# A change to a kernel

A Trainium2 kernel in raw Bass. Each change is traced through the code before it is run; then its result is given, and at the end why.

## The inputs

From the reference program:

~~~python
kernel_name = 'mk_decoder_preln_d4_seqx_r8_66ca7a'
~~~

The reference program's inputs, by name, type and shape:

~~~text
x: float32 [1, 1024, 128]
ctx_1024: float32 [1, 6404, 128]
mask_SxS_bc0: bool [1024, 1024]
mask_BxSxS2_if1: int32 [1, 1024, 6404]
mask_BxS2_bk0: bool [1, 6404]
mask_BxS2_if0: int32 [1, 6404]
L0_attn_Wq: float32 [128, 128]
L0_attn_Wk: float32 [32, 128]
L0_attn_Wv: float32 [32, 128]
L0_attn_Wp: float32 [128, 128]
L0_attn_q_gain: float32 [16]
L0_xattn_Wq: float32 [128, 128]
L0_xattn_Wk: float32 [128, 128]
L0_xattn_Wv: float32 [128, 128]
L0_xattn_hist_W: float32 [128, 256]
L0_xattn_hist_b: float32 [256]
L0_xattn_hist_ln_g: float32 [256]
L0_xattn_hist_ln_b: float32 [256]
L0_xattn_ctx_W1: float32 [256, 64]
L0_xattn_ctx_b1: float32 [64]
L0_xattn_ctx_W2: float32 [64, 1]
L0_xattn_ctx_b2: float32 [1]
L0_xattn_kg_W1: float32 [256, 128]
L0_xattn_kg_b1: float32 [128]
L0_xattn_kg_ln_g: float32 [128]
L0_xattn_kg_ln_b: float32 [128]
L0_xattn_kg_W2: float32 [128, 144]
L0_xattn_kg_b2: float32 [144]
L0_xattn_proj_W: float32 [128, 128]
L0_xattn_proj_b: float32 [128]
L0_ffn_Wg: float32 [128, 8]
L0_ffn_W1: float32 [8, 128, 256]
L0_ffn_W2: float32 [8, 256, 128]
L1_attn_time_decay: float32 [128]
L1_attn_time_first: float32 [128]
L1_attn_time_mix_k: float32 [1, 1, 128]
L1_attn_time_mix_v: float32 [1, 1, 128]
L1_attn_time_mix_r: float32 [1, 1, 128]
L1_attn_W_key: float32 [128, 128]
L1_attn_W_value: float32 [128, 128]
L1_attn_W_receptance: float32 [128, 128]
L1_attn_W_output: float32 [128, 128]
L1_xattn_Wq: float32 [128, 128]
L1_xattn_Wk: float32 [128, 128]
L1_xattn_Wv: float32 [128, 128]
L1_xattn_Wo: float32 [128, 128]
L1_xattn_bo: float32 [128]
L1_ffn_W1: float32 [128, 512]
L1_ffn_b1: float32 [512]
L1_ffn_W2: float32 [512, 128]
L1_ffn_b2: float32 [128]
L2_attn_w_qkv: float32 [384, 128]
L2_attn_w_out: float32 [128, 128]
L2_attn_b_out: float32 [128]
L2_attn_proj: float32 [8, 16, 128]
L2_xattn_q_w: float32 [128, 128]
L2_xattn_q_b: float32 [128]
L2_xattn_kv_w: float32 [128, 256]
L2_xattn_kv_b: float32 [256]
L2_xattn_proj_w: float32 [128, 128]
L2_xattn_proj_b: float32 [128]
L2_ffn_gate_w: bfloat16 [32, 128]
L2_ffn_bias: float32 [32]
L2_ffn_W1: bfloat16 [32, 128, 64]
L2_ffn_W3: bfloat16 [32, 128, 64]
L2_ffn_W2: bfloat16 [32, 64, 128]
L2_ffn_sw1: bfloat16 [64, 128]
L2_ffn_sw3: bfloat16 [64, 128]
L2_ffn_sw2: bfloat16 [128, 64]
L3_attn_Wq: float32 [4, 128, 128]
L3_attn_Wk: float32 [4, 128, 128]
L3_attn_Wv: float32 [4, 128, 128]
L3_attn_Wg: float32 [4, 128, 128]
L3_attn_Wo: float32 [4, 128, 128]
L3_attn_W1: float32 [4, 128, 256]
L3_attn_W2: float32 [4, 256, 128]
L3_attn_ln_scale: float32 [128]
L3_attn_ln_bias: float32 [128]
L3_attn_gn_scale: float32 [4, 128]
L3_attn_gn_bias: float32 [4, 128]
L3_xattn_Wk: float32 [128, 128]
L3_xattn_bk: float32 [128]
L3_xattn_Wv: float32 [128, 128]
L3_xattn_bv: float32 [128]
L3_xattn_Wq: float32 [128, 128]
L3_xattn_bq: float32 [128]
L3_xattn_Woff: float32 [80, 128]
L3_xattn_boff: float32 [80]
L3_xattn_Wo: float32 [128, 128]
L3_xattn_bo: float32 [128]
L3_ffn_W1: float32 [8, 128, 512]
L3_ffn_b1: float32 [8, 512]
L3_ffn_W2: float32 [8, 512, 128]
L3_ffn_b2: float32 [8, 128]
~~~

## The kernel

This version passes the check below. Parts that the changes do not touch are left out, as marked.

~~~python
from contextlib import ExitStack
import concourse.bass as bass
from concourse import mybir
P = 128
T = 1024
NT = T // P
D = 128
H = 16
HD = D // H
S = 6404
KT = (S + P - 1) // P
SP = KT * P
BANK = 512
# ... lines 14 to 28 left out
    def step(self, ins):
        ins.then_inc(self.sem, 1)
        self.n += 1
        self.eng.wait_ge(self.sem, self.base + self.n)
# ... lines 33 to 58 left out
def bc(ap, shape):
    while ap.ndim < len(shape):
        ap = ap.unsqueeze(ap.ndim)
    return ap.to_broadcast(list(shape))
def mid(ap, n):
    return ap.unsqueeze(1).to_broadcast([ap.shape[0], n, ap.shape[1]])
# ... lines 65 to 139 left out
        both = s.sb("both", [P, NT, 2])
# ... lines 141 to 273 left out
def experts(k, E, F, w1, w2, func, gate=None, b1=None, b2=None):
    nc = k.nc
    FC = F // P
    with Stage(nc) as s:
        hid = s.sb("hid", [P, 2, FC, T])
# ... lines 279 to 284 left out
        def _(pe):
# ... lines 286 to 294 left out
            def down_product(e):
# ... lines 296 to 298 left out
                for t in range(NT):
# ... lines 300 to 302 left out
                    for c in range(FC):
                        last = nc.tensor.matmul(out, hid[:, e % 2, c, t * P:(t + 1) * P], w2(e, c),
# ... lines 305 to 313 left out
        def _(act):
            for n in range(E * FC):
# ... lines 316 to 320 left out
                nc.scalar.activation(hid[:, e % 2, c, :],
# ... lines 322 to 336 left out
def relu_ffn(k):
    dr = k.dram
    F = 512
    FC = F // P
# ... lines 341 to 355 left out
def choice_ffn(k):
    nc, dr = k.nc, k.dram
    E, F = 8, 256
    FC = F // P
# ... lines 360 to 534 left out
def linear_attention(k):
    nc, dr = k.nc, k.dram
    HH, HW = 8, 16
    with Stage(nc) as s:
        wrows = s.sb("wrows", [HW, 2 * HH, D])
        proj = s.sb("proj", [HW, HH, D])
# ... lines 541 to 544 left out
        normalise(k, loads=[(wrows[:], dr["L2_attn_w_qkv"][0:2 * D].rearrange("(h j) i -> j h i", j=HW)),
                 (vrows[:], dr["L2_attn_w_qkv"][2 * D:3 * D]),
                 (proj[:], dr["L2_attn_proj"].rearrange("h j f -> j h f")),
                 (same[:], dr["c_same32"]), (b_out[:], row(k, "L2_attn_b_out", D))])
        folded = s.sb("folded", [P, 2 * HH, D])
        with Stage(nc) as g:
# ... lines 551 to 554 left out
            def _(pe):
                for i in range(2 * HH):
                    last = nc.tensor.matmul(k.ps[:, i // 4, (i % 4) * P:(i % 4 + 1) * P], wrows[:, i, :],
                                            proj[:, i % HH, :], start=True, stop=True)
# ... lines 559 to 573 left out
        with Stage(nc) as g:
# ... lines 575 to 580 left out
            qk = g.sem("qk")
# ... lines 582 to 590 left out
            def _(pe):
                def both(h):
# ... lines 593 to 596 left out
                    last.then_inc(qk, 1)
# ... lines 598 to 628 left out
            def _(dve):
# ... lines 630 to 634 left out
                def negative(h):
                    dve.wait_ge(qk, h + 1)
# ... lines 637 to 677 left out
def routed_ffn(k):
    nc, dr = k.nc, k.dram
    E, F, TOP = 32, 64, 4
    PLACES = 2 * (2 * 256) * TOP // E
    PAIRS = E // 2
    with Stage(nc) as s:
# ... lines 684 to 688 left out
        with Stage(nc) as g:
            raw = g.sb("raw", [P, 3, E * F], BF16)
            before = g.sb("before", [P, P])
            bias = g.sb("bias", [P, E])
            normalise(k, loads=[(raw[:, 0, :].rearrange("p (e f) -> p e f", e=E), dr["L2_ffn_W1"].rearrange("e d f -> d e f")),
                     (raw[:, 1, :].rearrange("p (e f) -> p e f", e=E), dr["L2_ffn_W3"].rearrange("e d f -> d e f")),
                     (raw[:, 2, :].rearrange("p (e d) -> p e d", d=D), dr["L2_ffn_W2"].rearrange("(q b) i d -> (b i) q d", b=2)),
# ... lines 696 to 715 left out
            def _(pool):
                nc.gpsimd.tensor_copy(wa[:].rearrange("p e f -> p (e f)"), raw[:, 0, :]).then_inc(wide, 1)
                nc.gpsimd.tensor_copy(wb[:].rearrange("p e f -> p (e f)"), raw[:, 1, :]).then_inc(wide, 1)
                nc.gpsimd.tensor_copy(wc[:].rearrange("p e f -> p (e f)"), raw[:, 2, :]).then_inc(wide, 1)
# ... lines 720 to 769 left out
        with Stage(nc) as g:
            act_a = g.sb("act_a", [P, 2, T])
            hid = g.sb("hid", [P, 2, T])
# ... lines 773 to 776 left out
            silu = g.sem("silu")
# ... lines 778 to 783 left out
            def _(pe):
                def up_products(q):
                    m = P if q < PAIRS else F
                    if q >= 1:
                        pe.wait_ge(silu, q)
# ... lines 789 to 805 left out
                def down_product(q):
                    pe.wait_ge(hid_ready, q + 1)
                    for t in range(NT):
                        m = P if q < PAIRS else F
                        w = wc[:, q, :] if q < PAIRS else k.wT["L2_ffn_sw2"][:]
                        last = nc.tensor.matmul(k.ps[:, 6 + t // 4, (t % 4) * P:(t % 4 + 1) * P],
                                                hid[0:m, q % 2, t * P:(t + 1) * P], w, start=(q == 0 and t % 4 == 0), stop=(q == PAIRS),
# ... lines 813 to 820 left out
            def _(act):
                for q in range(PAIRS + 1):
# ... lines 823 to 826 left out
                    nc.scalar.activation(act_a[0:m, q % 2, :], flat[0][0:m], ACT.Silu).then_inc(silu, 1)
            @block.vector
            def _(dve):
                for q in range(PAIRS + 1):
                    m = P if q < PAIRS else F
                    dve.wait_ge(silu, q + 1)
# ... lines 833 to 835 left out
                    one = nc.vector.tensor_tensor(hid[0:m, q % 2, :], flat[1][0:m], act_a[0:m, q % 2, :], ALU.mult)
                    if q < PAIRS:
# ... lines 838 to 840 left out
                        one = nc.vector.tensor_tensor(hid[:, q % 2, :], flat[2], hid[:, q % 2, :], ALU.mult)
# ... lines 842 to 914 left out
def context_sides(k, ctxT, wk, wv, bk, bv):
    nc = k.nc
    groups = [range(a, min(a + 4, KT)) for a in range(0, KT, 4)]
    with Stage(nc) as s:
# ... lines 919 to 961 left out
        def _(dve):
            dve.wait_ge(ones_set, 1)
            for g, ts in enumerate(groups):
# ... lines 965 to 977 left out
                else:
                    both = bv.rearrange("p (h d) -> p h d", d=HD).unsqueeze(1).to_broadcast([P, len(ts), H, HD])
# ... lines 980 to 1065 left out
def cross(k, q, out, mask8=None, maskT=None):
    nc = k.nc
    half = pieces()
# ... lines 1069 to 1079 left out
    with Stage(nc) as s:
# ... lines 1081 to 1120 left out
        def _(sp):
            sp.dma_start(fold[:], k.dram["c_fold"]).then_inc(fold_loaded, 16)
            for p in range(PAIRS):
# ... lines 1124 to 1128 left out
                for a in range(2):
# ... lines 1130 to 1133 left out
                    if p < 2:
                        sp.dma_start(kturned[a * SLOT + ONE:a * SLOT + ONE + 1, par, :].rearrange("p (t n) -> p t n", n=P),
                                     k.ends_dram.unsqueeze(0)).then_inc(ends_loaded[par], 16)
# ... lines 1137 to 1335 left out
def masked_attention(k):
    nc, dr = k.nc, k.dram
    with Stage(nc) as s:
# ... lines 1339 to 1346 left out
        with Stage(nc) as g:
            raw = g.sb("raw", [P, 3, S], I32)
# ... lines 1349 to 1358 left out
            def _(sp):
                for t in range(NT):
                    if t >= 3:
                        sp.wait_ge(kept, t - 1)
                    sp.dma_start(raw[:, t % 3, :], dr["mask_BxSxS2_if1"][0, t * P:(t + 1) * P]).then_inc(loaded[t % 3], 16)
            @block.scalar
            def _(act):
                for t in range(NT):
# ... lines 1367 to 1369 left out
                    nc.scalar.activation(scrap[:], raw[:, t % 3, :], ACT.Abs, accum_out=seen[:, t:t + 1]).then_inc(summed, 1)
            @block.vector
            def _(dve):
                o = InOrder(dve, order)
                nc.vector.memset(mask8[:, :, S:SP], 0.0).then_inc(kept, 1)
                for t in range(NT):
# ... lines 1376 to 1378 left out
                    nc.vector.tensor_scalar(mask8[:, t, 0:S].bitcast(mybir.dt.uint8), raw[:, t % 3, :], 0.0, byte[:, t:t + 1],
# ... lines 1380 to 1786 left out
def ternary_attention(k):
# ... lines 1788 to 1792 left out
    with Stage(nc) as s:
# ... lines 1794 to 1851 left out
        with Stage(nc) as g:
# ... lines 1853 to 1857 left out
            t2 = g.sb("t2", [P, NT, H, HD // 2])
# ... lines 1859 to 1874 left out
            def _(dve):
# ... lines 1876 to 1893 left out
                for src, heads, at, fac in ((q[:], H, 0, var[:, :, 0:H]), (kk, KVH, D, var[:, :, H:H + KVH])):
# ... lines 1895 to 1897 left out
                    cos, sin = (table[:, a].unsqueeze(2).to_broadcast([P, NT, heads, half]) for a in range(2))
                    x1, x2 = src4[:, :, :, 0:half], src4[:, :, :, half:HD]
                    u1, u2 = t1[:, :, 0:heads], t2[:, :, 0:heads]
# ... lines 1901 to 1906 left out
                    o.step(nc.vector.tensor_tensor(dst4, dst4, fac.unsqueeze(3).to_broadcast([P, NT, heads, HD]), ALU.mult))
# ... lines 1908 to 1930 left out
def context_kernels(k, kern, beside):
    nc, dr = k.nc, k.dram
    C, F = 2 * D, 64
    n = "L0_xattn_"
    with Stage(nc) as s:
# ... lines 1936 to 2010 left out
        with Stage(nc) as g:
            ehT = g.sb("ehT", [P, 2, SP])
            hid = g.sb("hid", [F, 2, BANK])
# ... lines 2014 to 2029 left out
            def _(pe):
# ... lines 2031 to 2050 left out
                def narrow(i):
                    lo, hi = chunks[i]
                    pe.wait_ge(hid_ready, i + 1)
                    for t in range(lo // P, hi // P):
                        last = nc.tensor.matmul(k.ps[:, 7, t:t + 1], hid[:, i % 2, t * P - lo:(t + 1) * P - lo], w2[:], start=True, stop=True)
# ... lines 2056 to 2066 left out
            def _(act):
                for p in range(len(parts) + 2):
# ... lines 2069 to 2077 left out
                    for i in of_part(p - 1):
# ... lines 2079 to 2082 left out
                        nc.scalar.activation(hid[:, i % 2, 0:hi - lo], k.ps[0:F, 4 + i % 3, 0:hi - lo], ACT.Gelu, bias=b1[:, 0:1]).then_inc(hid_ready, 1)
# ... lines 2084 to 2199 left out
def convolved_attention(k):
    nc, dr = k.nc, k.dram
    n = "L0_xattn_"
    with Stage(nc) as s:
# ... lines 2204 to 2219 left out
        with Stage(nc) as g:
# ... lines 2221 to 2240 left out
            def _(dve):
                o = InOrder(dve, order)
                for i, (src, parts) in enumerate(((qT, qparts), (kT, kparts))):
                    dve.wait_ge(product, i + 1)
                    made = k.ps[:, 2 * i:2 * i + 2, :].rearrange("p a b -> p (a b)")
                    if i == 0:
                        nc.vector.memset(flat[:, 0:1], 0.0).then_inc(order, 1)
                        nc.vector.memset(flat[:, T + 1:WINDOWS * WINDOW + 2], 0.0).then_inc(order, 1)
                        nc.vector.tensor_scalar(flat[:, 1:T + 1], made, HD ** -0.5, None, ALU.mult).then_inc(order, 1)
# ... lines 2250 to 2254 left out
                    else:
                        o.step(nc.vector.tensor_copy(kT[:], made))
# ... lines 2257 to 2272 left out
        def load_stacks(sp):
            for i, (stack, wide, use) in enumerate(((qstack, QW, (0, 1, 2, 0, 1, 0)), (kstack, T, (0, 0, 0, 1, 1, 2)))):
                sp.wait_ge(stored[i], 16)
                for slot, part in enumerate(use):
                    for odd in range(2):
                        first = 64 * odd + slot * HD
                        sp.dma_start(stack[first:first + HD],
                                     k.parts_dram[i, part, :, 0:wide].rearrange("(h o d) t -> o d h t", o=2, d=HD)[odd]).then_inc(loaded, 16)
# ... lines 2281 to 2304 left out
def planes(k, qstack, kstack, v, kern, shifts, out, loaded):
# ... lines 2306 to 2309 left out
    with Stage(nc) as s:
# ... lines 2311 to 2367 left out
        def score_at(pe, u, i):
# ... lines 2369 to 2373 left out
            for odd in range(2):
                own = 64 * odd
                last = nc.tensor.matmul(k.ps[:, 4 + odd, :], qstack[own:own + ONE, 2 * g + pair, win * P:(win + 1) * P],
# ... lines 2377 to 2514 left out
        def _(dve):
# ... lines 2516 to 2550 left out
            nc.vector.memset(plane[:], 0.0).then_inc(cleared, 1)
            nc.vector.memset(keep[:], 0).then_inc(cleared, 1)
            nc.vector.memset(lose[:], 0).then_inc(cleared, 1)
            nc.vector.memset(k.ps[:, 7, :], 0.0).then_inc(cleared, 1)
            dve.wait_ge(cleared, 4)
            by_row = kern[:].rearrange("p (h a c) -> p h a c", a=3, c=3)
            for a in range(3):
                weight = by_row[:, :, a, :].unsqueeze(3).to_broadcast([P, H, 3, ROWS_IN])
                place = shifts[:, a, :].unsqueeze(1).unsqueeze(1).to_broadcast([P, H, 3, ROWS_IN])
                o.step(nc.vector.tensor_tensor(spread[:] if a else bands[:], weight, place, ALU.mult))
                if a:
                    last = nc.vector.tensor_tensor(bands[:], bands[:], spread[:], ALU.add)
                    if a == 1:
                        o.step(last)
            last.then_inc(bands_ready, 1)
            for i in range(4):
                keep_some(0, i)
            keep_some(1, 0)
            for u in range(U + 3):
                if u >= 3:
                    finish(u - 3)
                if u < U:
                    keep_mixed(u, 0)
                if u + 1 < U:
                    for i in range(1, 4):
                        keep_some(u + 1, i)
                if u < U:
                    keep_mixed(u, 1)
                    place_top(u)
                if u + 2 < U:
                    keep_some(u + 2, 0)
class Tally:
    def __init__(self):
        self.at = {}
    def add(self, *name):
        assert name not in self.at
        self.at[name] = len(self.at) + 1
    def __call__(self, *name):
        return self.at[name]
CHUNK = 4
CHUNKS_OF_T = NT // CHUNK
LAYERS, RH, RW, RF = 4, 8, 16, 256
HASHED, HASH_F = 8, 512
NEAR = 5
HN = H * NEAR
LINE = 4 * HD
def last_steps():
    out = [("chain", c) for c in range(CHUNKS_OF_T)] + [("post", t) for t in range(CHUNK)]
    for half in range(CHUNKS_OF_T):
        out.append(("prepare", half))
        for e in range(HASHED):
            out.append(("expert", (half, e)))
            if half == 0 and e % 2 == 1:
                out.append(("post", CHUNK + e // 2))
        out.append(("finish", half))
    return out
def last_tallies():
    by_pe, by_act, by_dve = Tally(), Tally(), Tally()
    for kind, n in last_steps():
        if kind == "chain":
# ... lines 2611 to 2622 stand in the diff
                by_dve.add(e, n)
            by_act.add("dev4", n)
            for e in ("hT3", "qpT", "qp", "off"):
                by_pe.add(e, n)
        elif kind == "prepare":
            for e in ("var5", "h5", "hT5", "bucket"):
                by_dve.add(e, n)
            by_act.add("dev5", n)
            by_pe.add("hT5", n)
        elif kind == "expert":
            half, e = n
            for c in range(HASH_F // P):
                by_pe.add("widen", half, e, c)
                by_act.add("relu", half, e, c)
            if e == 0:
                by_pe.add("bucketT", half)
            else:
                by_pe.add("narrow", half, e - 1)
                by_dve.add("gated", half, e - 1)
        elif kind == "finish":
            by_pe.add("narrow", n, HASHED - 1)
            by_dve.add("gated", n, HASHED - 1)
            by_dve.add("acc", n)
            by_pe.add("accT", n)
        else:
            for e in ("used", "shifted", "sampled", "sT"):
                by_dve.add(e, n)
            by_act.add("exp", n)
            for e in ("sT", "ao"):
                by_pe.add(e, n)
    return by_pe, by_act, by_dve
def last_layer(k, out):
    nc = k.nc
    with Stage(nc) as s:
        layers_and_samples(k)
        stored = s.sem("stored")
        block = s.block()
        @block.sync
        def _(sp):
            sp.dma_start(out[0].rearrange("(t p) d -> p t d", p=P), k.x[:]).then_inc(stored, 16)
            sp.wait_ge(stored, 16)
def layers_and_samples(k):
    nc, dr = k.nc, k.dram
    n = "L3_xattn_"
    full, rest = S // P, S % P
    W = CHUNK * P
    by_pe, by_act, by_dve = last_tallies()
    steps = last_steps()
    lines_of = k.table_dram.rearrange("r (h c) -> (r h) c", h=H)
    with Stage(nc) as s:
        table = s.sb("table", [P, 2, NT, 8])
        within = s.sb("within", [P, RH * P])
        powers_in = s.sb("powers_in", [P, 2 * RH])
        blocks = s.sb("blocks", [P, P + 1])
        grow = s.sb("grow", [P, P])
        head_of = s.sb("head_of", [P, RH])
        ln = s.sb("ln", [P, 2])
        raw = s.sb("raw", [P, LAYERS, 4, D])
        wo = s.sb("wo", [P, LAYERS, D])
        gn = s.sb("gn", [P, 2, LAYERS])
# ... lines 2683 to 2713 left out
        loads += [(raw[:, :, j, :], dr["L3_attn_W" + m].rearrange("l p d -> p l d")) for j, m in enumerate("qkvg")]
# ... lines 2715 to 2719 left out
        turn_c = s.sb("turn_c", [P, NT, RW])
        turn_s = s.sb("turn_s", [P, NT, 2, RW // 2])
# ... lines 2722 to 2726 left out
        hTc = s.sb("hTc", [P, W])
        stats = s.sb("stats", [P, CHUNK, 6])
        both = s.sb("both", [P, CHUNK, 2])
# ... lines 2730 to 2733 left out
        t2 = s.sb("t2", [P, CHUNK, 2 * D])
        rot = s.sb("rot", [P, CHUNK, 2 * D])
        rin = s.sb("rin", [P, CHUNK, D])
        vpar = s.sb("vpar", [P, CHUNK * 2 * D + 2 * RW])
        siluT = s.sb("siluT", [P, W])
# ... lines 2739 to 2741 left out
        qv = s.sb("qv", [P, 4, W])
        kvm = s.sb("kvm", [P, CHUNK, D])
        state = s.sb("state", [P, LAYERS, CHUNK + 1, D])
        prod = s.sb("prod", [P, CHUNK, RH * P])
        carried = s.sb("carried", [P, W])
# ... lines 2747 to 2750 left out
        hid = t1[:].rearrange("p t n -> p (t n)")
        qpT = s.sb("qpT", [P, W])
        qp = k.h
        room = t2[:].rearrange("p t n -> p (t n)")
        pos, a, b = (room[:, j * CHUNK * HN:(j + 1) * CHUNK * HN].rearrange("p (t m) -> p t m", t=CHUNK) for j in range(3))
        c_ = rot[:].rearrange("p t n -> p (t n)")[:, 0:CHUNK * HN].rearrange("p (t m) -> p t m", t=CHUNK)
        index = s.sb("index", [P, NT, HN], U32)
        frac = s.sb("frac", [P, 2, NT, HN])
        line = s.sb("line", [P, 4, HN, LINE])
        room = prod[:].rearrange("p t n -> p (t n)")
        near = room[:, 0:HN * 2 * HD].rearrange("p (m d) -> p m d", m=HN)
        far = room[:, HN * 2 * HD:2 * HN * 2 * HD].rearrange("p (m d) -> p m d", m=HN)
        weighted = room[:, 2 * HN * 2 * HD:HN * 5 * HD].rearrange("p (m d) -> p m d", m=HN)
        score = s.sb("score", [P, HN])
        top = s.sb("top", [P, H])
        attended = s.sb("attended", [P, D])
        attT = s.sb("attT", [P, P])
        hash_small = s.sb("hash_small", [P, 4, CHUNK])
        hidden = [[t1[:, 0:2].rearrange("p t n -> p (t n)"), t1[:, 2:4].rearrange("p t n -> p (t n)"),
                   t2[:, 0:2].rearrange("p t n -> p (t n)"), t2[:, 2:4].rearrange("p t n -> p (t n)")],
                  [rot[:, 0:2].rearrange("p t n -> p (t n)"), rot[:, 2:4].rearrange("p t n -> p (t n)"),
                   k.hT[:, 0:BANK], k.hT[:, BANK:T]]]
        bucket_wide, bucketT, mixed, gated_out = kvm, rawT, carried, siluT
        tensor_done = s.sem("tensor_done")
        scalar_done = s.sem("scalar_done")
        vector_done = s.sem("vector_done")
        counted = s.sem("counted")
        spread = s.sem("spread")
        order = s.sem("order")
        gathered = [s.sem(f"gathered{i}") for i in range(4)]
        block = s.block()
        def slot(c, j):
            return (CHUNK * c + j) % (CHUNK + 1)
        def pair(ap):
            return ap.rearrange("p (t n) -> p t n", n=P)
        @block.gpsimd
        def _(pool):
            for t in range(NT):
                if t % CHUNK == 0:
                    pool.wait_ge(vector_done, by_dve("index", t // CHUNK))
                if t >= 4:
                    pool.wait_ge(vector_done, by_dve("used", t - 4))
                for j in range(HN):
                    nc.gpsimd.indirect_dma_start(line[:, t % 4, j, :], None, lines_of,
                                                 bass.IndirectOffsetOnAxis(ap=index[:, t, j:j + 1], axis=0)).then_inc(gathered[t % 4], 16)
        @block.tensor
        def _(pe):
            def turn_tiles(bank, src):
                for j in range(CHUNK):
                    last = nc.tensor.transpose(k.ps[:, bank, j * P:(j + 1) * P], src[:, j, :], k.ident[:])
                return last
            def between(c, i, n, bank=5):
                if c == 0 or i >= LAYERS // 2:
                    for _ in range(n):
                        nc.tensor.matmul(k.ps[:, bank, :], k.ident16[:], idle[:], start=True, stop=True)
            def all_heads(j):
                both = vpar[:, 2 * j * D:2 * (j + 1) * D + 2 * RW].rearrange("p (a n) -> p a n", a=2)[:, :, 0:D]
                return both.rearrange("p a (g n) -> p g a n", n=2 * RW)[:, :, :, 0:RW]
            def chain(c):
                for i in range(LAYERS):
                    if (c, i) != (0, 0):
                        between(c, i, 12)
                    pe.wait_ge(vector_done, by_dve("h1", c, i))
                    turn_tiles(4, hb).then_inc(tensor_done, 1)
# ... lines 2815 to 2828 stand in the diff
                        for j in range(CHUNK):
                            last = nc.tensor.transpose(k.ps[:, bank, j * P:(j + 1) * P], rot[:, j, m * D:(m + 1) * D], k.ident[:])
                    last.then_inc(tensor_done, 1)
                    pe.wait_ge(vector_done, by_dve("rin", c, i))
                    pe.wait_ge(scalar_done, by_act("odd", c, i))
                    for j in range(CHUNK):
                        last = nc.tensor.matmul(k.ps[:, 7, j * P:(j + 1) * P], rin[:, j, :], all_heads(j), start=True, stop=True)
                    last.then_inc(tensor_done, 1)
                    def scores(j):
                        for r in range(2):
                            rows = slice(64 * r, 64 * r + 64)
                            last = nc.tensor.matmul(k.ps[:, 2 * (j % 2) + r, :], kqT[rows, j * P:(j + 1) * P],
                                                    qv[rows, :, j * P:(j + 1) * P], start=True, stop=True)
                        last.then_inc(tensor_done, 1)
                    def weigh(j):
                        for a in range(2):
                            last = nc.tensor.matmul(k.ps[:, 4 + 2 * (j % 2), :], vpar[:, (2 * j + a) * D:(2 * j + a + 1) * D],
                                                    prod[:, j, :].rearrange("p (g a n) -> p g a n", a=2, n=P)[:, :, a, :],
                                                    start=(a == 0), stop=(a == 1))
                        last.then_inc(tensor_done, 1)
# ... lines 2849 to 2855 stand in the diff
                    scores(1)
                    pe.wait_ge(vector_done, by_dve("qin", c, i))
                    pe.wait_ge(vector_done, by_dve("state", c, i))
                    for j in range(CHUNK):
                        last = nc.tensor.matmul(k.ps[:, 7, j * P:(j + 1) * P], state[:, i, slot(c, j), :],
                                                kqT[:, W + j * P:W + (j + 1) * P], start=True, stop=True)
                    last.then_inc(tensor_done, 1)
                    pe.wait_ge(vector_done, by_dve("prod0", c, i))
                    scores(2)
                    weigh(0)
                    pe.wait_ge(vector_done, by_dve("prod1", c, i))
                    scores(3)
                    weigh(1)
                    pe.wait_ge(vector_done, by_dve("y0", c, i))
                    pe.wait_ge(vector_done, by_dve("prod2", c, i))
                    weigh(2)
                    pe.wait_ge(vector_done, by_dve("y1", c, i))
                    norm(0)
                    pe.wait_ge(vector_done, by_dve("prod3", c, i))
                    weigh(3)
                    between(c, i, 4, bank=0)
                    pe.wait_ge(vector_done, by_dve("y3", c, i))
                    norm(1)
                    between(c, i, 3, bank=0)
                    for j in range(CHUNK):
                        if j % 2 == 0:
                            pe.wait_ge(vector_done, by_dve(f"yT{j // 2}", c, i))
                        last = nc.tensor.matmul(k.ps[:, 1, j * P:(j + 1) * P], yT[:, j * P:(j + 1) * P], wo[:, i, :], start=True, stop=True)
                    last.then_inc(tensor_done, 1)
                    between(c, i, 12)
                    pe.wait_ge(vector_done, by_dve("h2", c, i))
                    turn_tiles(3, hb).then_inc(tensor_done, 1)
                    between(c, i, 2)
                    pe.wait_ge(vector_done, by_dve("hT2", c, i))
                    for m in range(2):
                        last = nc.tensor.matmul(k.ps[:, m, :], w1[:, i, m * P:(m + 1) * P], hTc[:], start=True, stop=True)
                    last.then_inc(tensor_done, 1)
                    between(c, i, 2)
                    pe.wait_ge(scalar_done, by_act("hid", c, i))
                    for j in range(CHUNK):
                        for m in range(2):
                            last = nc.tensor.matmul(k.ps[:, 2, j * P:(j + 1) * P], hid[:, m * W + j * P:m * W + (j + 1) * P], w2[:, i, m, :],
                                                    start=(m == 0), stop=(m == 1))
                    last.then_inc(tensor_done, 1)
                pe.wait_ge(vector_done, by_dve("h3", c))
                turn_tiles(3, hb).then_inc(tensor_done, 1)
                pe.wait_ge(vector_done, by_dve("hT3", c))
                nc.tensor.matmul(k.ps[:, 4, 0:W], k.wT[n + "Wq"][:], hTc[:], start=True, stop=True).then_inc(tensor_done, 1)
                for j in range(CHUNK):
                    last = nc.tensor.matmul(k.ps[:, 1, j * P:(j + 1) * P], hTc[:, j * P:(j + 1) * P], k.wT[n + "Wq"][:], start=True, stop=True)
                last.then_inc(tensor_done, 1)
                pe.wait_ge(vector_done, by_dve("qpT", c))
                for j in range(CHUNK):
                    last = nc.tensor.matmul(k.ps[:, 2, j * HN:(j + 1) * HN], qpT[:, j * P:(j + 1) * P], k.wT[n + "Woff"][:], start=True, stop=True)
                last.then_inc(tensor_done, 1)
            def post(t):
                pe.wait_ge(vector_done, by_dve("sampled", t))
                nc.tensor.transpose(k.ps[:, 5, 0:P], attended[:], k.ident[:]).then_inc(tensor_done, 1)
                pe.wait_ge(vector_done, by_dve("sT", t))
                nc.tensor.matmul(k.ps[:, 5, P:2 * P], attT[:], k.wT[n + "Wo"][:], start=True, stop=True).then_inc(tensor_done, 1)
            def down(half, e):
                if e >= 2:
                    pe.wait_ge(vector_done, by_dve("gated", half, e - 2))
                for c in range(HASH_F // P):
                    pe.wait_ge(scalar_done, by_act("relu", half, e, c))
                    last = nc.tensor.matmul(k.ps[:, 6 + e % 2, :], hw2[:, e, c, :], hidden[e % 2][c], start=(c == 0),
                                            stop=(c == HASH_F // P - 1))
                last.then_inc(tensor_done, 1)
            def prepare(half):
                pe.wait_ge(vector_done, by_dve("h5", half))
                turn_tiles(4, hb).then_inc(tensor_done, 1)
            def expert(half, e):
                if e == 0:
                    pe.wait_ge(vector_done, by_dve("hT5", half))
                for c in range(HASH_F // P):
                    if e:
                        pe.wait_ge(scalar_done, by_act("relu", half, e - 1, c))
                    nc.tensor.matmul(k.ps[:, c, :], hw1[:, e, c * P:(c + 1) * P], hTc[:], start=True, stop=True).then_inc(tensor_done, 1)
                if e == 0:
                    pe.wait_ge(vector_done, by_dve("bucket", half))
                    for j in range(CHUNK):
                        last = nc.tensor.matmul(k.ps[:, 4, j * P:(j + 1) * P], bucket_wide[:, j, :], k.ident[:], start=True, stop=True)
                    last.then_inc(tensor_done, 1)
                else:
                    down(half, e - 1)
            def finish(half):
                down(half, HASHED - 1)
                pe.wait_ge(vector_done, by_dve("acc", half))
                turn_tiles(4, mixed[:].rearrange("p (t n) -> p t n", n=P)).then_inc(tensor_done, 1)
            pe.wait_ge(counted, 1)
            nc.tensor.matmul(k.ps[:, 5, 0:1], k.ones[:], few[:, 0:1], start=True, stop=True).then_inc(spread, 1)
            for kind, m in steps:
                if kind == "chain":
                    chain(m)
                elif kind == "post":
                    post(m)
                elif kind == "prepare":
                    prepare(m)
                elif kind == "expert":
                    expert(*m)
                else:
                    finish(m)
        @block.scalar
        def _(act):
            def root(dst, src, at):
                act.wait_ge(vector_done, at)
                nc.scalar.activation(dst[:], src[:], ACT.Sqrt).then_inc(scalar_done, 1)
            def chain(c):
# ... lines 2964 to 2978 stand in the diff
                        half = slice(2 * P * two, 2 * P * (two + 1))
                        act.wait_ge(tensor_done, by_pe(f"norm{two}", c, i))
                        nc.scalar.activation(spread_T[:, half], k.ps[:, 5, half], ACT.Sqrt, bias=eps[:, 0:1],
                                             scale=1.0 / RW).then_inc(scalar_done, 1)
                    root(dev, var, by_dve("var3", c, i))
                    act.wait_ge(tensor_done, by_pe("up", c, i))
                    nc.scalar.activation(hid, k.ps[:, 0:2, :].rearrange("p b n -> p (b n)"), ACT.Gelu_apprx_tanh).then_inc(scalar_done, 1)
                root(dev, var, by_dve("var4", c))
            def post(t):
                act.wait_ge(vector_done, by_dve("shifted", t))
                nc.scalar.activation(score[:], score[:], ACT.Exp).then_inc(scalar_done, 1)
            def prepare(half):
                root(dev, var, by_dve("var5", half))
            def expert(half, e):
                for c in range(HASH_F // P):
                    act.wait_ge(tensor_done, by_pe("widen", half, e, c))
                    if e >= 2:
                        act.wait_ge(tensor_done, by_pe("narrow", half, e - 2))
                    nc.scalar.activation(hidden[e % 2][c], k.ps[:, c, :], ACT.Relu, bias=hb1[:, e, c:c + 1]).then_inc(scalar_done, 1)
            def finish(half):
                pass
            act.wait_ge(loaded, n_loads)
            for kind, m in steps:
                if kind == "chain":
                    chain(m)
                elif kind == "post":
                    post(m)
                elif kind == "prepare":
                    prepare(m)
                elif kind == "expert":
                    expert(*m)
                else:
                    finish(m)
        @block.vector
        def _(dve):
            o = InOrder(dve, order)
            def centre(src, dst, stats, both, var, dev, inv, at, width):
                for j in range(width):
                    o.step(nc.vector.bn_stats(stats[:, j, :], src[j]))
                    o.step(nc.vector.bn_aggr(both[:, j, :], stats[:, j, :]))
                nc.vector.tensor_scalar(var[:], both[:, :, 1], 1e-5, None, ALU.add).then_inc(vector_done, 1)
                dve.wait_ge(scalar_done, at)
                o.step(nc.vector.reciprocal(inv[:], dev[:]))
                for j in range(width - 1):
                    o.step(nc.vector.tensor_scalar(dst[:, j, :], src[j], both[:, j, 0:1], inv[:, j:j + 1], ALU.subtract, ALU.mult))
                j = width - 1
                return nc.vector.tensor_scalar(dst[:, j, :], src[j], both[:, j, 0:1], inv[:, j:j + 1], ALU.subtract, ALU.mult)
            def heads(ap):
                return ap.rearrange("p t (h d) -> p t h d", d=RW)
            def members(ap, odd):
                return ap.rearrange("p t (h f two) -> p t h f two", two=2, f=RW // 2)[:, :, :, :, odd]
            def grown(c, i, j):
                return nc.vector.scalar_tensor_tensor(out=state[:, i, slot(c, j + 1), :], in0=state[:, i, slot(c, j), :],
                                                      scalar=blocks[:, P:P + 1], in1=kvm[:, j, :], op0=ALU.mult, op1=ALU.add)
            def retention(c, i):
                mine = [X[:, j, :] for j in range(CHUNK)]
                centre(mine, hb, stats, both, var, dev, inv, by_act("dev1", c, i), CHUNK).then_inc(vector_done, 1)
# ... lines 3036 to 3049 stand in the diff
                fall = powers_in[:, RH:2 * RH].unsqueeze(1).unsqueeze(3).to_broadcast([P, CHUNK, RH, RW])
                nc.vector.tensor_tensor(heads(rin[:]), heads(rot[:, :, D:2 * D]), fall, ALU.mult).then_inc(vector_done, 1)
                dve.wait_ge(tensor_done, by_pe("turns", c, i))
                shape = [P, 4, W]
                nc.vector.tensor_tensor(qv[:], k.ps[:, 4, :].unsqueeze(1).to_broadcast(shape), fourth[:].unsqueeze(2).to_broadcast(shape),
                                        ALU.mult).then_inc(vector_done, 1)
                nc.vector.tensor_tensor(pair(kqT[:, W:2 * W]), pair(k.ps[:, 4, :]), mid(grow[:], CHUNK), ALU.mult).then_inc(vector_done, 1)
                dve.wait_ge(tensor_done, by_pe("kv", c, i))
                o.step(nc.vector.tensor_tensor(kvm[:], pair(k.ps[:, 7, :]), mid(blocks[:, 0:P], CHUNK), ALU.mult))
                for j in range(CHUNK - 2):
                    o.step(grown(c, i, j))
                grown(c, i, CHUNK - 2).then_inc(vector_done, 1)
                dve.wait_ge(vector_done, by_dve("state", c, i))
                o.step(grown(c, i, CHUNK - 1))
                def product(j):
                    nc.vector.tensor_tensor(prod[:, j, :].rearrange("p (r n) -> p r n", r=2), k.ps[:, 2 * (j % 2):2 * (j % 2) + 2, :],
                                            within[:].rearrange("p (r n) -> p r n", r=2), ALU.mult).then_inc(vector_done, 1)
                def gathered_heads(j):
                    mine = slice(j * P, (j + 1) * P)
                    dve.wait_ge(tensor_done, by_pe(f"pv{j}", c, i))
                    for g in range(4):
                        rows = slice(32 * g, 32 * g + 32)
                        o.step(nc.vector.tensor_tensor(rawT[rows, mine], k.ps[rows, 4 + 2 * (j % 2), g * P:(g + 1) * P],
                                                       carried[rows, mine], ALU.add))
                    nc.vector.tensor_tensor(sq[:, mine], rawT[:, mine], rawT[:, mine], ALU.mult).then_inc(vector_done, 1)
                def scaled(two):
                    half = slice(2 * P * two, 2 * P * (two + 1))
                    dve.wait_ge(scalar_done, by_act("dev2b" if two else "dev2a", c, i))
                    o.step(nc.vector.reciprocal(spread_T[:, half], spread_T[:, half]))
                    o.step(nc.vector.scalar_tensor_tensor(out=rawT[:, half], in0=spread_T[:, half], scalar=gn[:, 0, i:i + 1],
                                                          in1=rawT[:, half], op0=ALU.mult, op1=ALU.mult))
                    nc.vector.scalar_tensor_tensor(out=yT[:, half], in0=rawT[:, half], scalar=gn[:, 1, i:i + 1],
                                                   in1=siluT[:, half], op0=ALU.add, op1=ALU.mult).then_inc(vector_done, 1)
                dve.wait_ge(tensor_done, by_pe("scores0", c, i))
                product(0)
                dve.wait_ge(tensor_done, by_pe("scores1", c, i))
                product(1)
                dve.wait_ge(tensor_done, by_pe("carried", c, i))
                o.step(nc.vector.tensor_copy(carried[:], k.ps[:, 7, :]))
                gathered_heads(0)
                dve.wait_ge(tensor_done, by_pe("scores2", c, i))
                product(2)
                gathered_heads(1)
                dve.wait_ge(tensor_done, by_pe("scores3", c, i))
                product(3)
                gathered_heads(2)
                dve.wait_ge(scalar_done, by_act("silu", c, i))
                scaled(0)
                gathered_heads(3)
                scaled(1)
                dve.wait_ge(tensor_done, by_pe("wo", c, i))
                o.step(nc.vector.tensor_tensor(X[:], X[:], pair(k.ps[:, 1, :]), ALU.add))
                centre(mine, hb, stats, both, var, dev, inv, by_act("dev3", c, i), CHUNK).then_inc(vector_done, 1)
                dve.wait_ge(tensor_done, by_pe("hT2", c, i))
                nc.vector.tensor_scalar(hTc[:], k.ps[:, 3, 0:W], ln[:, 0:1], ln[:, 1:2], ALU.mult, ALU.add).then_inc(vector_done, 1)
                dve.wait_ge(tensor_done, by_pe("down", c, i))
                o.step(nc.vector.tensor_tensor(X[:], X[:], pair(k.ps[:, 2, :]), ALU.add))
            def chain(c):
                ts = slice(CHUNK * c, CHUNK * c + CHUNK)
                outer = [k.x[:, CHUNK * c + j, :] for j in range(CHUNK)]
                o.step(centre(outer, X, stats, both, var, dev, inv, by_act("dev", c), CHUNK))
# ... lines 3111 to 3113 left out
                centre(outer, hb, stats, both, var, dev, inv, by_act("dev4", c), CHUNK).then_inc(vector_done, 1)
                dve.wait_ge(tensor_done, by_pe("hT3", c))
                nc.vector.tensor_copy(hTc[:], k.ps[:, 3, 0:W]).then_inc(vector_done, 1)
# ... lines 3117 to 3140 left out
            def post(t):
# ... lines 3142 to 3148 left out
                q = qp[:, t, :].rearrange("p (h d) -> p h d", h=H).unsqueeze(2).to_broadcast([P, H, NEAR, HD])
# ... lines 3150 to 3155 left out
                dve.wait_ge(scalar_done, by_act("exp", t))
# ... lines 3157 to 3169 left out
            def prepare(half):
                mine = [k.x[:, CHUNK * half + j, :] for j in range(CHUNK)]
                centre(mine, hb, stats, both, var, dev, inv, by_act("dev5", half), CHUNK).then_inc(vector_done, 1)
                dve.wait_ge(tensor_done, by_pe("hT5", half))
                nc.vector.tensor_copy(hTc[:], k.ps[:, 4, :]).then_inc(vector_done, 1)
# ... lines 3175 to 3186 left out
            def expert(half, e):
                if e == 0:
                    dve.wait_ge(tensor_done, by_pe("bucketT", half))
                    o.step(nc.vector.tensor_copy(bucketT[:], k.ps[:, 4, :]))
                    o.step(nc.vector.tensor_scalar(qv[:, 1, :], bucketT[:], float(HASHED - 1), None, ALU.is_equal))
                else:
                    gated(half, e - 1)
            def gated(half, e):
                o.step(nc.vector.tensor_scalar(qv[:, e % 2, :], bucketT[:], float(e), None, ALU.is_equal))
                o.step(nc.vector.tensor_tensor(yT[:], qv[:, 0, :], qv[:, 1, :], ALU.add))
# ... lines 3197 to 3213 left out
            o.step(nc.vector.memset(state[:], 0.0))
# ... lines 3215 to 3220 left out
            by_head_v = raw[:, :, 2, :].rearrange("p l (h d) -> p l h d", d=RW)
            o.step(nc.vector.tensor_reduce(mean_v[:].rearrange("p (l h) -> p l h", l=LAYERS), by_head_v, AX.X, ALU.add))
            o.step(nc.vector.tensor_scalar(mean_v[:], mean_v[:], 1.0 / RW, None, ALU.mult))
            o.step(nc.vector.tensor_tensor(by_head_v, by_head_v,
                                           bc(mean_v[:].rearrange("p (l h) -> p l h", l=LAYERS), [P, LAYERS, RH, RW]), ALU.subtract))
            by_two = turn_c[:].rearrange("p t (f two) -> p t f two", two=2)
            o.step(nc.vector.tensor_copy(by_two, bc(table[:, 0], [P, NT, RW // 2, 2])))
            o.step(nc.vector.tensor_scalar(turn_s[:, :, 0, :], table[:, 1], -1.0, None, ALU.mult))
            o.step(nc.vector.tensor_copy(turn_s[:, :, 1, :], table[:, 1]))
# ... lines 3230 to 3329 left out
        k.ps = k.ctx.enter_context(nc.psum_tensor("ps", [P, NBANK, BANK], F32))
# ... lines 3331 to 3357 left out
        both = np.stack([np.cos(ang), np.sin(ang)]).astype(f)
# ... lines 3359 to 3394 left out
~~~

## The check

Each version is built for the chip and then run in the instruction-level simulator with its race detector on. The run must end, and the outputs must be finite and agree with the reference within bounds. A version can fail by a data race, a semaphore race, a deadlock, NaN or inf, wrong values, a read of memory that it has not written, or a refusal by the build. The simulator fills memory that was never written with NaN and refuses most reads of bytes that still belong to an earlier tile.

## Change 1, to the kernel above

~~~diff
--- before.py
+++ after.py
@@ -2611,12 +2611,12 @@
             by_dve.add("var", n)
             by_act.add("dev", n)
             for i in range(LAYERS):
-                for e in ("var1", "h1", "hT1", "rotq", "rotk", "rin", "qv", "qin", "state", "prod0", "prod1", "y0", "prod2", "y1", "prod3",
+                for e in ("var1", "h1", "hT1", "read", "rotq", "rotk", "rin", "qv", "qin", "state", "prod0", "prod1", "y0", "prod2", "y1", "prod3",
                           "y2", "yT0", "y3", "yT1", "var3", "h2", "hT2"):
                     by_dve.add(e, n, i)
-                for e in ("dev1", "even", "odd", "silu", "kq", "dev2a", "dev2b", "dev3", "hid"):
+                for e in ("dev1", "silu", "even", "odd", "kq", "dev2a", "dev2b", "dev3", "hid"):
                     by_act.add(e, n, i)
-                for e in ("hT1", "proj", "v", "g", "turns", "kv", "scores0", "scores1", "carried", "scores2", "pv0", "scores3", "pv1", "pv2", "norm0", "pv3",
+                for e in ("hT1", "proj", "g", "turns", "kv", "scores0", "scores1", "carried", "scores2", "pv0", "scores3", "pv1", "pv2", "norm0", "pv3",
                           "norm1", "wo", "hT2", "up", "down"):
                     by_pe.add(e, n, i)
             for e in ("var4", "h3", "hT3", "qpT", "index"):
@@ -2815,14 +2815,10 @@
                     between(c, i, 2)
                     pe.wait_ge(vector_done, by_dve("hT1", c, i))
                     for j in range(CHUNK):
-                        last = nc.tensor.matmul(k.ps[:, j // 2, 2 * P * (j % 2):2 * P * (j % 2 + 1)], hTc[:, j * P:(j + 1) * P],
-                                                raw[:, i, 0:2, :].rearrange("p m d -> p (m d)"), start=True, stop=True)
+                        last = nc.tensor.matmul(k.ps[:, j, 0:3 * D], hTc[:, j * P:(j + 1) * P],
+                                                raw[:, i, 0:3, :].rearrange("p m d -> p (m d)"), start=True, stop=True)
                     last.then_inc(tensor_done, 1)
-                    for j in range(CHUNK):
-                        last = nc.tensor.matmul(k.ps[:, 2, j * P:(j + 1) * P], hTc[:, j * P:(j + 1) * P], raw[:, i, 2, :],
-                                                start=True, stop=True)
-                    last.then_inc(tensor_done, 1)
-                    nc.tensor.matmul(k.ps[:, 3, :], raw[:, i, 3, :], hTc[:], start=True, stop=True).then_inc(tensor_done, 1)
+                    nc.tensor.matmul(k.ps[:, 7, :], raw[:, i, 3, :], hTc[:], start=True, stop=True).then_inc(tensor_done, 1)
                     between(c, i, 2)
                     for m, bank, made in ((0, 4, "rotq"), (1, 6, "rotk")):
                         pe.wait_ge(vector_done, by_dve(made, c, i))
@@ -2849,7 +2845,6 @@
                     def norm(two):
                         nc.tensor.matmul(k.ps[:, 5, 2 * P * two:2 * P * (two + 1)], blocks[:, 0:P], sq[:, 2 * P * two:2 * P * (two + 1)],
                                          start=True, stop=True).then_inc(tensor_done, 1)
-                    pe.wait_ge(scalar_done, by_act("silu", c, i))
                     pe.wait_ge(scalar_done, by_act("kq", c, i))
                     pe.wait_ge(vector_done, by_dve("qv", c, i))
                     scores(0)
@@ -2964,15 +2959,15 @@
                 root(dev, var, by_dve("var", c))
                 for i in range(LAYERS):
                     root(dev, var, by_dve("var1", c, i))
-                    act.wait_ge(tensor_done, by_pe("v", c, i))
-                    made = k.ps[:, 2, :].rearrange("p (t g a d) -> p t g a d", g=4, a=2, d=RW)
+                    act.wait_ge(tensor_done, by_pe("g", c, i))
+                    nc.scalar.activation(siluT[:], k.ps[:, 7, :], ACT.Silu).then_inc(scalar_done, 1)
+                    act.wait_ge(vector_done, by_dve("read", c, i))
+                    made = k.ps[:, 0:CHUNK, 2 * D:3 * D].rearrange("p t (g a d) -> p t g a d", g=4, a=2, d=RW)
                     kept = vpar[:, 0:2 * W].rearrange("p (t a g n) -> p t a g n", a=2, g=4, n=2 * RW)
                     for a in range(2):
                         for j in range(CHUNK):
                             last = nc.scalar.copy(kept[:, j, a, :, a * RW:(a + 1) * RW], made[:, j, :, a, :])
                         last.then_inc(scalar_done, 1)
-                    act.wait_ge(tensor_done, by_pe("g", c, i))
-                    nc.scalar.activation(siluT[:], k.ps[:, 3, :], ACT.Silu).then_inc(scalar_done, 1)
                     act.wait_ge(tensor_done, by_pe("turns", c, i))
                     nc.scalar.copy(kqT[:, 0:W], k.ps[:, 6, :]).then_inc(scalar_done, 1)
                     for two in range(2):
@@ -3036,14 +3031,15 @@
                 dve.wait_ge(tensor_done, by_pe("hT1", c, i))
                 nc.vector.tensor_scalar(hTc[:], k.ps[:, 4, 0:W], ln[:, 0:1], ln[:, 1:2], ALU.mult, ALU.add).then_inc(vector_done, 1)
                 dve.wait_ge(tensor_done, by_pe("proj", c, i))
-                qk = k.ps[:, 0:2, :].rearrange("p b (t n) -> p (b t) n", t=2)
+                qk = k.ps[:, 0:CHUNK, 0:2 * D]
                 ts = slice(CHUNK * c, CHUNK * c + CHUNK)
                 shape = [P, CHUNK, 2 * RH, RW]
                 o.step(nc.vector.tensor_tensor(heads(t1[:]), heads(qk), turn_c[:, ts, :].unsqueeze(2).to_broadcast(shape), ALU.mult))
                 half = [P, CHUNK, 2 * RH, RW // 2]
-                for odd in range(2):
-                    o.step(nc.vector.tensor_tensor(members(t2[:], odd), members(qk, 1 - odd),
-                                                   turn_s[:, ts, odd, :].unsqueeze(2).to_broadcast(half), ALU.mult))
+                o.step(nc.vector.tensor_tensor(members(t2[:], 0), members(qk, 1), turn_s[:, ts, 0, :].unsqueeze(2).to_broadcast(half), ALU.mult))
+                nc.vector.tensor_tensor(members(t2[:], 1), members(qk, 0), turn_s[:, ts, 1, :].unsqueeze(2).to_broadcast(half),
+                                        ALU.mult).then_inc(vector_done, 1)
+                dve.wait_ge(vector_done, by_dve("read", c, i))
                 nc.vector.tensor_tensor(rot[:, :, 0:D], t1[:, :, 0:D], t2[:, :, 0:D], ALU.add).then_inc(vector_done, 1)
                 nc.vector.tensor_tensor(rot[:, :, D:2 * D], t1[:, :, D:2 * D], t2[:, :, D:2 * D], ALU.subtract).then_inc(vector_done, 1)
                 dve.wait_ge(vector_done, by_dve("rotk", c, i))
~~~

### Trace

1. The diff, hunk by hunk.
- Hunk 1: `by_dve` gains "read" after "hT1"; `by_act` moves "silu" before "even"; `by_pe` loses "v". These are the counts of `vector_done`, `scalar_done`, `tensor_done`.
- Hunk 2: the q, k, v projection becomes one matmul per tile into `k.ps[:, j, 0:3 * D]`, banks 0 to 3, 384 columns; the gate matmul moves from bank 3 to bank 7.
- Hunk 3: PE's wait on `by_act("silu", c, i)` before `scores(0)` is removed.
- Hunk 4: ACT waits on "g", runs Silu from bank 7 into `siluT`, waits on "read", then copies v from `k.ps[:, 0:CHUNK, 2 * D:3 * D]` into `vpar`.
- Hunk 5: `qk` becomes `k.ps[:, 0:CHUNK, 0:2 * D]`; the second `members` multiply increments `vector_done` instead of `order`, and DVE waits on "read".

2. Do the tallies match the increments? For c=0, i=0, DVE increments: var 1, var1 2, h1 3, hT1 4, the new multiply 5, rotq 6, rotk 7. The list gives "read" = 5, "rotq" = 6. ACT: dev 1, dev1 2, Silu 3, a=0 copies 4, a=1 copies 5, kq 6, matching "silu", "even", "odd", "kq". PE: hT1 1, proj 2, g 3, turns 4. One increment and one name are gone on PE, one of each is added on DVE. No printed line still looks up "v". Per layer DVE counts 23, ACT 9, PE 20, so for c=0, i=1 "read" is 28 and "g" is 23, in issue order.

3. Shapes and legality. `raw[:, i, 0:3, :]` of `[P, LAYERS, 4, D]` is 384 contiguous elements, and the output is 384 fp32, 1536 bytes from the start of bank j, inside a 2048-byte bank. `made` splits 128 columns as 4 × 2 × 16, and `made[:, j, :, a, :]` is [P, 4, 16], equal to the `kept` slice. For j=3, a=1 it reads bank 3, columns 256 + 32g + 16 to 256 + 32g + 31, ending at 383. `heads(qk)` is [P, 4, 16, 16], with a step of 512 elements between tiles, that is the next bank of the same partition. Each multiply has one PSUM input. Index 0, 1, 2 of `raw` is q, k, v by `enumerate("qkvg")`, so columns 0:256 are q and k, and 256:384 are v. Columns 384:512 are not read by either view.

4. Can ACT and DVE meet in banks 0 to 3? The Trainium skill, "PSUM — Partial Sum Buffer", states that two engines on one bank and quadrant collide even when both read and the columns differ. DVE reads these banks three times: the `heads(t1[:])` multiply and `members(t2[:], 0)`, each under `o.step`, which increments `order` and waits for it, then `members(t2[:], 1)`, which carries "read". ACT's copies stand behind `act.wait_ge(vector_done, by_dve("read", c, i))`, so all three reads are complete. DVE's next access to these banks is `product(0)`, behind "scores0". PE issues `scores(0)` after `pe.wait_ge(scalar_done, by_act("odd", c, i))`. ACT is alone in banks 0 to 3 between those two waits.

5. Are the projection writes ordered after earlier readers of banks 0 to 3, now that bank 3 takes them too? They follow the wait on `by_dve("hT1", c, i)`. For c=0, i=1 the earlier readers in layer 0 are DVE's `product`, the `hTc` write from bank 3 (carries "hT2"), and the two adds into `X` from banks 1 and 2 (under `o.step`), all complete before "hT1". ACT's Gelu on banks 0 and 1 carries "hid", which PE awaited before the down matmuls. For c=1, i=0 the reader of bank 3 carries "hT3" = an earlier count than "hT1" of chunk 1. The reads of banks 1 and 2 at the end of `chain` are left out; both banks took projection writes at the same point behind the same wait, which is unchanged.

6. Bank 7, the gate write. In layer i−1 DVE reads bank 7 in `o.step(...tensor_tensor(kvm[:], pair(k.ps[:, 7, :])...` and `o.step(nc.vector.tensor_copy(carried[:], k.ps[:, 7, :]))`. Both complete before DVE reaches "hT1" of layer i, which PE awaits before the gate matmul. For c=0, i=0 no printed line of this stage touches bank 7 earlier: `between` uses banks 5 and 0, and the experts' `6 + e % 2` come after both chains in `last_steps`. `start=True` over all 512 columns overwrites the bank whole.

7. Bank 7, Silu against the kv matmuls. `nc.tensor.matmul(k.ps[:, 7, j * P:(j + 1) * P], rin[:, j, :], ...` must not start before Silu has read the bank. PE waits on "odd", 5 for the first layer, and Silu posts 3. `scalar_done` is incremented by ACT alone, and the value 5 needs five increments from the five instructions issued so far, of which Silu is one; kq cannot post yet ahead of them on a FIFO queue. Reaching 5 therefore includes Silu's completion. For c=1, i=3 the same holds with "odd" = "silu" + 2. This wait also covers what the removed wait of hunk 3 guarded: bank 3 is no longer read by Silu, and the wait on "kq" still precedes `scores(0)`.

8. `siluT` and `vpar` are written at new points. Silu now follows "g" directly. The previous readers of `siluT` are `scaled(0)` and `scaled(1)`, carrying "yT0" and "yT1", which PE awaited before the wo matmuls of layer i−1, ahead of "g" of layer i. DVE still waits on "silu" before `scaled(0)`. The `vpar` copies follow "g", and matmuls complete in program order, so the kv and `weigh` reads of layer i−1 are done. The projection is complete too, since "g" = "proj" + 1.

9. The adds into `rot` read both halves of `t2` and `t1`. `dve.wait_ge(vector_done, by_dve("read", c, i))` orders them after the odd half, and `o.step` after the rest. `order` loses one increment together with its `self.n += 1`, so later steps stay in count.

10. Is there a wait cycle? PE posts "proj" and "g" needing only "hT1". DVE needs "proj" to post "read", "rotq", "rotk", "rin". ACT needs "g", then "read", to post "odd". PE needs "rotq" and "rotk" for "turns", then "rin" and "odd" for "kv". ACT needs "turns" only after "odd". Each wait is met by an instruction that depends on earlier ones only, so the chain runs through.

11. Weighing. Counts agree, shapes agree, and no cycle forms. The riskiest new accesses are ACT's v copies from banks that DVE also reads, closed by `act.wait_ge(vector_done, by_dve("read", c, i))`, and the reuse of bank 7 after Silu, closed by `pe.wait_ge(scalar_done, by_act("odd", c, i))`. The forecast is a pass.

Verdict before the run: it passes the check (chance of passing: 88 in 100).

### Result

The version passed the check.

## Why change 1 passed

A near version failed with a data race:

~~~text
PsumBankConflict: PSUM bank conflict (core 0): Activation READ(ps) and the earlier DVE READ(ps) both use PSUM bank 0, partitions 0-31, and nothing orders them: the earlier instruction is DVE instruction #6711 and engine Activation is only synchronized with DVE instructions through #6710.
Prior Instruction I-55829 : DVE TensorTensor wait:S[tensor_done_1]>=2 out=[dt.float32@t1_2_set:[[1024, 128], [1, 1024]]] in=[dt.float32@ps_set:[[4096, 128], [512, 4], [1, 256]], dt.float32@turn_c_1_set:[[128, 128], [16, 4], [0, 16], [1, 16]]] op=AluOpType.mult  update:S[order_31]++1
[cut]
~~~

From that version to this one (the hunks that bear on the fault; 2 others are left out):

~~~diff
--- before.py
+++ after.py
@@ -2612,8 +2612,8 @@
             by_act.add("dev", n)
             for i in range(LAYERS):
-                for e in ("var1", "h1", "hT1", "rotq", "rotk", "rin", "qv", "qin", "state", "prod0", "prod1", "y0", "prod2", "y1", "prod3",
+                for e in ("var1", "h1", "hT1", "read", "rotq", "rotk", "rin", "qv", "qin", "state", "prod0", "prod1", "y0", "prod2", "y1", "prod3",
                           "y2", "yT0", "y3", "yT1", "var3", "h2", "hT2"):
                     by_dve.add(e, n, i)
-                for e in ("dev1", "even", "odd", "silu", "kq", "dev2a", "dev2b", "dev3", "hid"):
+                for e in ("dev1", "silu", "even", "odd", "kq", "dev2a", "dev2b", "dev3", "hid"):
                     by_act.add(e, n, i)
                 for e in ("hT1", "proj", "g", "turns", "kv", "scores0", "scores1", "carried", "scores2", "pv0", "scores3", "pv1", "pv2", "norm0", "pv3",
@@ -2960,5 +2960,7 @@
                 for i in range(LAYERS):
                     root(dev, var, by_dve("var1", c, i))
-                    act.wait_ge(tensor_done, by_pe("proj", c, i))
+                    act.wait_ge(tensor_done, by_pe("g", c, i))
+                    nc.scalar.activation(siluT[:], k.ps[:, 7, :], ACT.Silu).then_inc(scalar_done, 1)
+                    act.wait_ge(vector_done, by_dve("read", c, i))
                     made = k.ps[:, 0:CHUNK, 2 * D:3 * D].rearrange("p t (g a d) -> p t g a d", g=4, a=2, d=RW)
                     kept = vpar[:, 0:2 * W].rearrange("p (t a g n) -> p t a g n", a=2, g=4, n=2 * RW)
@@ -3037,7 +3037,8 @@
                 o.step(nc.vector.tensor_tensor(heads(t1[:]), heads(qk), turn_c[:, ts, :].unsqueeze(2).to_broadcast(shape), ALU.mult))
                 half = [P, CHUNK, 2 * RH, RW // 2]
-                for odd in range(2):
-                    o.step(nc.vector.tensor_tensor(members(t2[:], odd), members(qk, 1 - odd),
-                                                   turn_s[:, ts, odd, :].unsqueeze(2).to_broadcast(half), ALU.mult))
+                o.step(nc.vector.tensor_tensor(members(t2[:], 0), members(qk, 1), turn_s[:, ts, 0, :].unsqueeze(2).to_broadcast(half), ALU.mult))
+                nc.vector.tensor_tensor(members(t2[:], 1), members(qk, 0), turn_s[:, ts, 1, :].unsqueeze(2).to_broadcast(half),
+                                        ALU.mult).then_inc(vector_done, 1)
+                dve.wait_ge(vector_done, by_dve("read", c, i))
                 nc.vector.tensor_tensor(rot[:, :, 0:D], t1[:, :, 0:D], t2[:, :, 0:D], ALU.add).then_inc(vector_done, 1)
                 nc.vector.tensor_tensor(rot[:, :, D:2 * D], t1[:, :, D:2 * D], t2[:, :, D:2 * D], ALU.subtract).then_inc(vector_done, 1)
~~~

The change puts q, k and v of tile j into one bank, `k.ps[:, j, 0:3 * D]`. DVE reads columns 0:256 of banks 0 to 3 and ACT copies columns 256:384 of the same banks. The starting kernel was protected by placement: `qk` lay in banks 0 and 1, v in bank 2.

The deciding rule is in the Trainium skill, "PSUM — Partial Sum Buffer": two engines on one bank and quadrant collide even when both read disjoint columns, with wrong data measured on trn2. The message applies the same rule.

The line that holds is `act.wait_ge(vector_done, by_dve("read", c, i))`. "read" is posted by the `members(t2[:], 1)` multiply, the last of DVE's three reads; the first two complete under `o.step`.

In the near version the copies stood behind `act.wait_ge(tensor_done, by_pe("proj", c, i))` alone, the count DVE also waits on, so both engines were released together. The message's I-55829 waits on `tensor_done_1>=2`, which is "proj" for c=0, i=0, writes `t1` and reads `[512, 4], [1, 256]` of `ps`: the `heads(t1[:])` multiply. The Activation read is cut from the message; it is likely the first `nc.scalar.copy` from `made`, j=0, in bank 0. The passing version on a chip: not run.

The trace in hindsight. Step 4 decided it: it named the read-against-read bank rule and the wait on "read", the fault the near version shows. Step 7 has one false phrase, "the five instructions issued so far": ACT has issued eleven (two Sqrt, Silu, eight copies), five of which increment `scalar_done`. Its conclusion stands. Step 5's list of the earlier readers in layer 0 leaves out DVE's three reads of `qk` and ACT's v copies; PE awaited "rotk", which follows "read", and "odd" in that layer, so its conclusion stands too. The counts of step 2 (23, 9, 20, 28, 23) recompute. Step 5 rested on left-out lines for the reads of banks 1 and 2 at the end of `chain`, and closed on the unchanged wait; the run settles that doubt for the simulator only.

To carry over. When merged matmuls put outputs read by different engines into one PSUM bank, check that one engine's first read is ordered after the other engine's last read of that bank, as here by a wait on a semaphore posted by that last read. A shared wait on the producing matmul does not order the two readers, even on disjoint columns.
